# A change to a kernel

A Trainium2 kernel in Tile for eight cores. Each change is traced through the code before it is run; then its result is given, and at the end why.

## The inputs

From the reference program:

~~~python
kernel_name = 'mk_seq_preln_d1_jaxref_r4_785af5'
~~~

The reference program's inputs, by name, type and shape, before any split over the cores:

~~~text
L0_attn_x: bfloat16 [32, 512, 256]
L0_attn_Wq: bfloat16 [256, 256]
L0_attn_Wk: bfloat16 [256, 256]
L0_attn_Wv: bfloat16 [256, 256]
L0_attn_Wu: bfloat16 [256, 256]
L0_attn_bu: bfloat16 [256]
L0_ffn_W_r: bfloat16 [256, 256]
L0_ffn_W_k: bfloat16 [256, 256]
L0_ffn_W_v: bfloat16 [256, 256]
L0_ffn_mu_r: bfloat16 [256]
L0_ffn_mu_k: bfloat16 [256]
~~~

## The kernel

This version passes the check below.

~~~python
import numpy as np
from concourse import bass, mybir
BF = mybir.dt.bfloat16
F32 = mybir.dt.float32
ACT = mybir.ActivationFunctionType
ALU = mybir.AluOpType
NB = 4
T = 512
C = 256
NCORES = 8
def input_shard_spec():
    return {"L0_attn_x": (("core_a", "core_b", "hbm"), None, None)}
def _np_bf16(a):
    return a.astype(mybir.dt.np(BF))
def kernel(tc, ins, outs):
    nc = tc.nc
    x_d = ins["L0_attn_x"]
    out_d = outs[0]
    half = 128
    theta = (1.0 / 10000.0 ** (np.arange(half, dtype=np.float32) / np.float32(half))).astype(np.float32)
    ang = theta[:, None] * np.arange(T, dtype=np.float32)[None, :]
    cs_np = np.stack([np.cos(ang), np.sin(ang)], axis=1).astype(np.float32)
    cs_d = nc.inline_tensor(_np_bf16(cs_np.reshape(128, 2 * T)), name="rope_cs")
    id_d = nc.inline_tensor(_np_bf16(np.eye(128, dtype=np.float32)), name="ident")
    ET = mybir.EngineType
    from contextlib import ExitStack
    with ExitStack() as es:
        const = es.enter_context(tc.tile_pool(name="const", bufs=1))
        wk = es.enter_context(tc.tile_pool(name="wk", bufs=2))
        wkp = es.enter_context(tc.tile_pool(name="wkp", bufs=10))
        ps_s = es.enter_context(tc.tile_pool(name="ps_s", bufs=3, space=bass.MemoryType.PSUM))
        ps_av = es.enter_context(tc.tile_pool(name="ps_av", bufs=1, space=bass.MemoryType.PSUM))
        ps_m = es.enter_context(tc.tile_pool(name="ps_m", bufs=1, space=bass.MemoryType.PSUM))
        every = const.tile([128, 2 * NB, NCORES, 2 * C], BF, name="every")
        cc_ = es.enter_context(tc.collective(replica_groups=[list(range(8))], shared_outs=[every[:]], sems=2 * NB))
        es.enter_context(tc.manual_schedule(engines={ET.PE, ET.Activation, ET.DVE, ET.Pool, ET.SP}))
        def mt(shape, dt, name):
            return ps_m.tile(shape, dt, tag="m", name=name)
        def st_(shape, dt, name):
            return ps_s.tile(shape, dt, tag="s", name=name)
        xt = [const.tile([128, 4, C], BF, name=f"x{b}") for b in range(NB)]
        ident = const.tile([128, 128], BF, name="identb")
        cs = const.tile([128, 2, T], BF, name="cs")
        def load_x(b, t0, t1):
            nc.sync.dma_start(out=xt[b][:, t0:t1, :],
                              in_=x_d[b, 128 * t0:128 * t1].rearrange("(a p) c -> p a c", p=128))
        def load_w(name, perm, eng):
            w = const.tile([128, 2, C], BF, name="w_" + name)
            src = ins[name]
            pat = "(p a) c -> p a c" if perm else "(a p) c -> p a c"
            eng.dma_start(out=w[:], in_=src[:, :].rearrange(pat, a=2))
            return w
        load_x(0, 0, 2)
        w_q = load_w("L0_attn_Wq", True, nc.scalar)
        nc.scalar.dma_start(out=ident[:], in_=id_d[:, :])
        w_k = load_w("L0_attn_Wk", True, nc.scalar)
        load_x(0, 2, 4)
        nc.sync.dma_start(out=cs[:].rearrange("p a t -> p (a t)"), in_=cs_d[:, :])
        w_v = load_w("L0_attn_Wv", False, nc.sync)
        mhalf = const.tile([128, 4], F32, name="mhalf")
        nc.gpsimd.memset(mhalf[:], -0.5)
        qk = [const.tile([128, 4, 2, T], BF, name=f"qk{i}") for i in range(2)]
        va = [const.tile([128, 4, 16, 17], BF, name=f"va{i}") for i in range(2)]
        nc.vector.memset(qk[0][:].rearrange("p a b t -> p (a b t)").bitcast(F32), 0.0)
        nc.gpsimd.memset(va[0][:, :, :, 16:17], 1.0)
        late = {}
        def late_loads():
            for b in range(1, NB):
                load_x(b, 0, 4)
            late["w_u"] = load_w("L0_attn_Wu", False, nc.sync)
            late["wf_r"] = load_w("L0_ffn_W_r", False, nc.sync)
            late["wf_k"] = load_w("L0_ffn_W_k", False, nc.sync)
            late["wf_v"] = load_w("L0_ffn_W_v", False, nc.sync)
            mu = const.tile([128, 2, 2], F32, name="mu")
            nc.gpsimd.dma_start(out=mu[:, 0, :], in_=ins["L0_ffn_mu_r"][:].rearrange("(a p) -> p a", p=128))
            nc.gpsimd.dma_start(out=mu[:, 1, :], in_=ins["L0_ffn_mu_k"][:].rearrange("(a p) -> p a", p=128))
            bu = const.tile([128, C], F32, name="bu")
            nc.gpsimd.dma_start(out=bu[:], in_=ins["L0_attn_bu"][:].unsqueeze(0).broadcast_to([128, C]))
            nc.gpsimd.memset(qk[1][:].rearrange("p a b t -> p (a b t)").bitcast(F32), 0.0)
            nc.gpsimd.memset(va[1][:, :, :, 16:17], 1.0)
            late["mu"], late["bu"] = mu, bu
        def transpose_w(w, p):
            for cc in range(2):
                for dd in range(2):
                    nc.tensor.transpose(p[:, cc, dd * 128:(dd + 1) * 128], w[:, dd, cc * 128:(cc + 1) * 128], ident[:])
        def wt_tile(name):
            return const.tile([128, 2, C], BF, name="wt_" + name)
        ffw = {}
        def ffn_u():
            p = mt([128, 2, C], BF, "pw")
            transpose_w(late["w_u"], p)
            ffw["u"] = wt_tile("u")
            nc.vector.tensor_copy(ffw["u"][:], p[:])
        def ffn_plain(key):
            p = mt([128, 2, C], BF, "pw")
            transpose_w(late["wf_" + key], p)
            ffw[key] = wt_tile("f" + key)
            nc.vector.tensor_copy(ffw[key][:], p[:])
        def ffn_v():
            p = mt([128, 2, C], BF, "pw")
            transpose_w(late["wf_v"], p)
            ffw["v"] = wt_tile("v2")
            nc.vector.tensor_scalar_mul(ffw["v"][:], p[:], 0.5)
        def ln_stats(src, n):
            st = wk.tile([128, n, 6], F32, tag=f"st{n}", name="st")
            mv = wk.tile([128, n, 2], F32, tag=f"mv{n}", name="mv")
            rs = wk.tile([128, n], F32, tag=f"rs{n}", name="rs")
            for i in range(n):
                nc.vector.bn_stats(out=st[:, i, :], in_=src[:, i, :])
            for i in range(n):
                nc.vector.bn_aggr(out=mv[:, i, :], in_=st[:, i, :])
            nc.gpsimd.tensor_scalar(out=rs[:], in0=mv[:, :, 1], scalar1=1e-5, scalar2=None, op0=ALU.add)
            nc.gpsimd.tensor_tensor(out=rs[:], in0=rs[:], in1=mhalf[:, :n], op=ALU.pow)
            return mv, rs
        def ln_apply(src, n, out, mv, rs):
            for i in range(n):
                nc.vector.tensor_scalar(out=out[:, i, :], in0=src[:, i, :], scalar1=mv[:, i, 0:1],
                                        scalar2=rs[:, i:i + 1], op0=ALU.subtract, op1=ALU.mult)
        state = {}
        xnT = [None] * NB
        xb = [None] * NB
        def pre_stats(b):
            state["mv"] = ln_stats(xt[b], 4)
        def pre_apply(b):
            xn = wk.tile([128, 4, C], BF, tag="xn", name="xn")
            state["xn"] = xn
            ln_apply(xt[b], 4, xn, *state["mv"])
            pre_xb(b)
        def pre_xb(b):
            xb[b] = wk.tile([128, 4, C], F32, tag="xb", name="xb")
            for t in range(4):
                nc.gpsimd.tensor_tensor(out=xb[b][:, t, :], in0=xt[b][:, t, :], in1=late["bu"][:], op=ALU.add)
        def pre_xnT(b):
            xn = state["xn"]
            p = mt([128, 2, T], BF, "pxt")
            for cc in range(2):
                for t in range(4):
                    nc.tensor.transpose(p[:, cc, t * 128:(t + 1) * 128], xn[:, t, cc * 128:(cc + 1) * 128], ident[:])
            xnT[b] = wk.tile([128, 2, T], BF, tag="xnT", name="xnT")
            nc.vector.tensor_copy(xnT[b][:], p[:])
        def proj(b, w_i, e, p, t0, t1):
            wt = (wt_q, wt_k)[w_i]
            wtv = wt[:].rearrange("p a (e d) -> p a e d", e=2)
            for cc in range(2):
                nc.tensor.matmul(p, lhsT=wtv[:, cc, e, :], rhs=xnT[b][:, cc, t0:t1], start=(cc == 0), stop=(cc == 1))
        def pre_proj(b, w_i, e):
            if e == 0:
                state[("tt", w_i)] = wk.tile([128, 4, T], BF, tag="ropet", name="ropet")
            p = mt([128, T], F32, "pqk")
            proj(b, w_i, e, p[:], 0, T)
            eo = wk.tile([128, T], BF, tag="eo", name="eo")
            nc.vector.tensor_copy(eo[:], p[:])
            nc.vector.tensor_tensor(out=state[("tt", w_i)][:, 2 * e:2 * e + 2, :],
                                    in0=eo[:].unsqueeze(1).broadcast_to([128, 2, T]), in1=cs[:], op=ALU.mult)
        def rope(b, w0, w1, eng_re, eng_im, tt, t0, t1, tag, q2=None):
            n = t1 - t0
            pool = wk if tag == "f" else const
            re = pool.tile([128, w1 - w0, n], BF, tag="re" + tag, name="re")
            im = pool.tile([128, w1 - w0, n], BF, tag="im" + tag, name="im")
            eng_re.tensor_tensor(out=re[:], in0=tt[:, :, 0, :], in1=tt[:, :, 3, :], op=ALU.subtract)
            eng_im.tensor_tensor(out=im[:], in0=tt[:, :, 1, :], in1=tt[:, :, 2, :], op=ALU.add)
            for g in range(4):
                for r, (t_, q_) in enumerate(((re, nc.sync), (im, q2 or nc.sync))):
                    q_.dma_start(out=qk[b % 2][r:128:4, g, w0:w1, t0:t1], in_=t_[32 * g:32 * g + 32, :, :])
        def pre_v(b, tp, p=None, eng=None):
            if p is None:
                p = mt([128, 2, C], F32, "pv")
            for t in range(2):
                tok = (2 * tp + t) * 128
                for cc in range(2):
                    nc.tensor.matmul(p[:, t, :], lhsT=xnT[b][:, cc, tok:tok + 128], rhs=wt_v[:, cc, :],
                                     start=(cc == 0), stop=(cc == 1))
            if eng is None:
                nc.vector.tensor_copy(va[b % 2][:, 2 * tp:2 * tp + 2, :, 0:16],
                                      p[:].rearrange("p t (h d) -> p t h d", d=16))
            else:
                nc.scalar.copy(va[b % 2][:, 2 * tp:2 * tp + 2, :, 0:16],
                               p[:].rearrange("p t (h d) -> p t h d", d=16))
        x2T = [None] * NB
        def post_at(u):
            at = state[("attn", u)]
            p = mt([128, 2, 256], BF, "pat")
            for cc in range(2):
                for t in range(2):
                    nc.tensor.transpose(p[:, cc, t * 128:(t + 1) * 128], at[:, t, cc * 128:(cc + 1) * 128], ident[:])
            atT = wk.tile([128, 2, 256], BF, tag="atT", name="atT")
            nc.vector.tensor_copy(atT[:], p[:])
            state[("atT", u)] = atT
        def post_wu(u):
            b, qh = divmod(u, 2)
            atT = state[("atT", u)]
            p2 = mt([128, 2, C], F32, "pwu")
            for t in range(2):
                for cc in range(2):
                    nc.tensor.matmul(p2[:, t, :], lhsT=atT[:, cc, t * 128:(t + 1) * 128], rhs=ffw["u"][:, cc, :],
                                     start=(cc == 0), stop=(cc == 1))
            x1 = wk.tile([128, 2, C], F32, tag="x1", name="x1")
            nc.vector.tensor_tensor(out=x1[:], in0=p2[:], in1=xb[b][:, 2 * qh:2 * qh + 2, :], op=ALU.add)
            state[("x1", u)] = x1
            state["mv2"] = ln_stats(x1, 2)
        def post_apply(u):
            x2n = wk.tile([128, 2, C], BF, tag="x2n", name="x2n")
            ln_apply(state[("x1", u)], 2, x2n, *state["mv2"])
            state["x2n"] = x2n
        def post_x2T(u):
            b, qh = divmod(u, 2)
            x2n = state["x2n"]
            p = mt([128, 2, 256], BF, "px2")
            for cc in range(2):
                for t in range(2):
                    nc.tensor.transpose(p[:, cc, t * 128:(t + 1) * 128], x2n[:, t, cc * 128:(cc + 1) * 128], ident[:])
            if qh == 0:
                x2T[b] = wk.tile([128, 2, 2 + T], BF, tag="x2T", name="x2T")
                nc.vector.memset(x2T[b][:, :, 0:2], 0.0)
            o = 2 + 256 * qh
            xx = x2T[b]
            nc.vector.tensor_copy(xx[:, :, o:o + 256], p[:])
            dx = wk.tile([128, 2, 256], BF, tag="dx", name="dx")
            state["dx"] = dx
            nc.gpsimd.tensor_tensor(out=dx[:], in0=xx[:, :, o:o + 256], in1=xx[:, :, o - 1:o + 255], op=ALU.subtract)
            xk = wk.tile([128, 2, 256], BF, tag="xk", name="xk")
            xr = wk.tile([128, 2, 256], BF, tag="xr", name="xr")
            state[("xk", u)], state[("xr", u)] = xk, xr
            for cc in range(2):
                nc.gpsimd.tensor_scalar(out=xr[:, cc, :], in0=dx[:, cc, :], scalar1=late["mu"][:, 0, cc:cc + 1],
                                        scalar2=None, op0=ALU.mult)
            nc.gpsimd.tensor_tensor(out=xr[:], in0=xr[:], in1=xx[:, :, o - 1:o + 255], op=ALU.add)
        def post_xk(u):
            b, qh = divmod(u, 2)
            o = 2 + 256 * qh
            dx, xx, xk = state["dx"], x2T[b], state[("xk", u)]
            for cc in range(2):
                nc.vector.scalar_tensor_tensor(out=xk[:, cc, :], in0=dx[:, cc, :], scalar=late["mu"][:, 1, cc:cc + 1],
                                               in1=xx[:, cc, o - 1:o + 255], op0=ALU.mult, op1=ALU.add)
        def post_k(u):
            xk = state[("xk", u)]
            p = mt([128, 2, 256], F32, "pk")
            for f in range(2):
                for cc in range(2):
                    nc.tensor.matmul(p[:, f, :], lhsT=ffw["k"][:, cc, f * 128:(f + 1) * 128],
                                     rhs=xk[:, cc, :], start=(cc == 0), stop=(cc == 1))
            ks = wk.tile([128, 2, 256], BF, tag="ks", name="ks")
            rk = wk.tile([128, 2, 256], BF, tag="rk", name="rk")
            nc.vector.tensor_scalar_max(rk[:], p[:], 0.0)
            nc.vector.tensor_tensor(out=ks[:], in0=rk[:], in1=rk[:], op=ALU.mult)
            state[("ks", u)] = ks
        def post_r(u):
            xr = state[("xr", u)]
            p2 = mt([128, 2, C], F32, "pr")
            for t in range(2):
                for cc in range(2):
                    nc.tensor.matmul(p2[:, t, :], lhsT=xr[:, cc, 128 * t:128 * t + 128], rhs=ffw["r"][:, cc, :],
                                     start=(cc == 0), stop=(cc == 1))
            state["pr"] = p2
        def post_tanh(u):
            th = wk.tile([128, 2, C], F32, tag="th", name="th")
            nc.scalar.activation(th[:], state["pr"][:], ACT.Tanh, scale=0.5)
            state[("th", u)] = th
        def post_v2(u):
            b, qh = divmod(u, 2)
            ks, th, x1 = state[("ks", u)], state[("th", u)], state[("x1", u)]
            p = mt([128, 2, C], F32, "pv2")
            for t in range(2):
                for f in range(2):
                    nc.tensor.matmul(p[:, t, :], lhsT=ks[:, f, t * 128:(t + 1) * 128], rhs=ffw["v"][:, f, :],
                                     start=(f == 0), stop=(f == 1))
            o = wk.tile([128, 2, C], F32, tag="o", name="o")
            nc.vector.scalar_tensor_tensor(out=o[:], in0=th[:], scalar=1.0, in1=p[:], op0=ALU.add, op1=ALU.mult)
            y = wk.tile([128, 2 * C], BF, tag="y", name="y")
            nc.vector.tensor_tensor(out=y[:], in0=o[:].rearrange("p a c -> p (a c)"),
                                    in1=x1[:].rearrange("p a c -> p (a c)"), op=ALU.add)
            cc_.remote_dma_broadcast_einops(every[:, u], y[:], remote_sem=cc_.sems[u], repeat="R p f -> S p R f")
        def store(u):
            b, qh = divmod(u, 2)
            cc_.wait_inc(cc_.sems[u], 16, acquire=[every[:, u]])
            for t in range(2):
                o0 = qh * 256 + t * 128
                nc.sync.dma_start(
                    out=out_d[:, o0:o0 + 128, :].rearrange("(r b) p c -> b p r c", b=NB)[b],
                    in_=every[:, u, :, t * C:(t + 1) * C])
        NSLOT = 8 * 2 * NB
        order = [(g, kp) for g in range(4) for kp in range(2)]
        order0 = [(g, kp) for kp in range(2) for g in range(4)]
        def gk(k):
            return order0[k] if k < 8 else order[k % 8]
        s_tiles = {}
        p_tiles = {}
        def emit_S(k):
            u, i = divmod(k, 8)
            b, qh = divmod(u, 2)
            g, kp = gk(k)
            tl = [st_([128, 2, 2, 256], F32, "s") for _ in range(2)]
            for kl in range(2):
                for j in range(4):
                    kc = 2 * kp + kl
                    nc.tensor.matmul(tl[j // 2][:, j % 2, kl, :],
                                     lhsT=qk[b % 2][32 * j:32 * j + 32, g, 1, kc * 128:(kc + 1) * 128],
                                     rhs=qk[b % 2][32 * j:32 * j + 32, g, 0, qh * 256:(qh + 1) * 256],
                                     start=(kl == 0), stop=(kl == 1), skip_group_check=True)
            s_tiles[k] = tl
        def emit_exp(k, h):
            p = wkp.tile([128, 2, 2, 256], BF, tag="p", name="p")
            nc.scalar.activation(p[:], s_tiles[k][h][:], ACT.Exp, scale=0.25)
            p_tiles[(k, h)] = p
        def emit_AV(k, hh):
            u, i = divmod(k, 8)
            b, qh = divmod(u, 2)
            g, kp = gk(k)
            if (g % 2, kp, hh) == (0, 0, 0):
                state["av"] = ps_av.tile([128, 2, 8, 17], F32, tag="av", name="av")
                if g == 0:
                    state[("attn", u)] = wk.tile([128, 2, C], BF, tag="attn", name="attn")
            av = state["av"]
            p = p_tiles.pop((k, hh))
            for jj in range(2):
                j = 2 * hh + jj
                for kl in range(2):
                    for t in range(2):
                        first = (g % 2, kp, j, kl, t) == (0, 0, 0, 0, 0)
                        last = (g % 2, kp, j, kl, t) == (1, 1, 3, 1, 1)
                        nc.tensor.matmul(av[:, t, 4 * (g % 2) + j, :], lhsT=p[:, jj, kl, t * 128:(t + 1) * 128],
                                         rhs=va[b % 2][:, 2 * kp + kl, 4 * g + j, :], start=first, stop=last,
                                         skip_group_check=True)
            if (g % 2, kp, hh) == (1, 1, 1):
                rc = wk.tile([128, 2, 8, 1], F32, tag="rc", name="rc")
                nc.vector.reciprocal(rc[:], av[:, :, :, 16:17])
                hb = (g // 2) * 128
                nc.vector.tensor_tensor(
                    out=state[("attn", u)][:, :, hb:hb + 128].rearrange("p t (h d) -> p t h d", d=16),
                    in0=av[:, :, :, 0:16], in1=rc[:].broadcast_to([128, 2, 8, 16]), op=ALU.mult)
        av_plan = {k: ([], [(k - 1, 1), (k, 0)]) for k in range(NSLOT + 1)}
        for k in range(4, NSLOT + 1, 4):
            av_plan[k] = ([(k - 1, 1)], [(k, 0)] if k < NSLOT else [])
        av_plan.update({0: ([], [(0, 0)]), 1: ([], [(0, 1), (1, 0)]), 2: ([], [(1, 1)]), 3: ([], []), 4: ([], [(4, 0)]),
                        5: ([], [(4, 1), (5, 0)]), 6: ([(5, 1)], [(2, 0), (2, 1)]),
                        7: ([], [(3, 0), (3, 1), (6, 0)]), 8: ([(6, 1), (7, 0), (7, 1)], [(8, 0)])})
        jobs = {}
        def at(k, pos, fn):
            jobs.setdefault((k, pos), []).append(fn)
        def run(k, pos):
            for f in jobs.get((k, pos), []):
                f()
        for u in range(2 * NB):
            k0 = 8 * (u + 1)
            at(k0 + 1, "a", lambda u=u: post_at(u))
            at(k0 + 2, "a", lambda u=u: post_wu(u))
            at(k0 + 3, "c", lambda u=u: post_apply(u))
            at(k0 + 4, "a", lambda u=u: post_x2T(u))
            at(k0 + 5, "c", lambda u=u: post_xk(u))
            at(k0 + 6, "a", lambda u=u: post_k(u))
            at(k0 + 7, "a", lambda u=u: post_r(u))
            at(k0 + 7, "t", lambda u=u: post_tanh(u))
            at(k0 + 8, "b", lambda u=u: post_v2(u))
            at(k0 + 11, "b", lambda u=u: store(u))
        at(0, "b", late_loads)
        at(4, "a", ffn_u)
        at(5, "a", lambda: ffn_plain("k"))
        at(6, "a", lambda: ffn_plain("r"))
        at(7, "b", ffn_v)
        at(5, "b", lambda: pre_xb(0))
        for b in range(1, NB):
            k0 = 16 * (b - 1)
            d = 3 if b == 1 else 0
            at(k0 + d, "c", lambda b=b: pre_stats(b))
            at(k0 + 1 + d, "c", lambda b=b: pre_apply(b))
            at(k0 + 3 + d, "b", lambda b=b: pre_xnT(b))
            at(k0 + 4 + d, "b", lambda b=b: pre_proj(b, 0, 0))
            at(k0 + 5 + d, "b", lambda b=b: pre_proj(b, 0, 1))
            at(k0 + 5 + d, "b", lambda b=b: rope(b, 0, 1, nc.gpsimd, nc.gpsimd, state[("tt", 0)][:].unsqueeze(1), 0, T, "f"))
            at(k0 + 7 + d, "b", lambda b=b: pre_proj(b, 1, 0))
            at(k0 + 8 + d, "a", lambda b=b: pre_proj(b, 1, 1))
            at(k0 + 8 + d, "b", lambda b=b: rope(b, 1, 2, nc.gpsimd, nc.vector, state[("tt", 1)][:].unsqueeze(1), 0, T, "f"))
            at(k0 + 11, "b", lambda b=b: pre_v(b, 0))
            at(k0 + 13, "a", lambda b=b: pre_v(b, 1))
        pq = st_([128, 2, C], BF, "pwq")
        transpose_w(w_q, pq)
        wt_q = wt_tile("q")
        nc.scalar.copy(wt_q[:], pq[:])
        pk_ = st_([128, 2, C], BF, "pwk")
        transpose_w(w_k, pk_)
        wt_k = wt_tile("k")
        nc.scalar.copy(wt_k[:], pk_[:])
        wt_v = wt_tile("v")
        xnT[0] = wk.tile([128, 2, T], BF, tag="xnT", name="xnT")
        xn0 = wk.tile([128, 4, C], BF, tag="xn", name="xn")
        mvs = [ln_stats(xt[0][:, 2 * h:2 * h + 2, :], 2) for h in range(2)]
        def half_xnT(h):
            ln_apply(xt[0][:, 2 * h:2 * h + 2, :], 2, xn0[:, 2 * h:2 * h + 2, :], *mvs[h])
            p = mt([128, 2, 256], BF, "pxt")
            for cc in range(2):
                for t in range(2):
                    nc.tensor.transpose(p[:, cc, t * 128:(t + 1) * 128], xn0[:, 2 * h + t, cc * 128:(cc + 1) * 128], ident[:])
            nc.vector.tensor_copy(xnT[0][:, :, 256 * h:256 * h + 256], p[:])
        def half_proj(h, w_i, alloc, tt):
            for e in range(2):
                pp = alloc([128, 256], F32, "pqk")
                proj(0, w_i, e, pp[:], 256 * h, 256 * h + 256)
                nc.vector.tensor_tensor(out=tt[:, 2 * e:2 * e + 2, :], in0=pp[:].unsqueeze(1).broadcast_to([128, 2, 256]),
                                        in1=cs[:, :, 256 * h:256 * h + 256], op=ALU.mult)
        def second_half(w_i):
            tt = const.tile([128, 1, 4, 256], BF, tag="tth1", name="tth1")
            half_proj(1, w_i, mt, tt[:, 0])
            rope(0, w_i, w_i + 1, nc.vector, nc.vector, tt, 256, 512, "h1")
        half_xnT(0)
        tt0 = const.tile([128, 2, 4, 256], BF, name="tth0")
        half_proj(0, 0, st_, tt0[:, 0])
        half_proj(0, 1, st_, tt0[:, 1])
        rope(0, 0, 2, nc.vector, nc.vector, tt0, 0, 256, "h0", q2=nc.scalar)
        pv = mt([128, 2, C], BF, "pwv")
        transpose_w(w_v, pv)
        nc.scalar.copy(wt_v[:], pv[:])
        pre_v(0, 0, eng=nc.scalar)
        emit_S(0)
        emit_exp(0, 0)
        emit_exp(0, 1)
        half_xnT(1)
        at(0, "a", lambda: second_half(1))
        at(1, "a", lambda: second_half(0))
        at(2, "a", lambda: pre_v(0, 1))
        for k in range(NSLOT + 12):
            if k + 1 < NSLOT:
                emit_S(k + 1)
                emit_exp(k + 1, 0)
            pa, pb = av_plan.get(k, ([], []))
            for w in pa:
                emit_AV(*w)
            run(k, "c")
            run(k, "a")
            for w in pb:
                emit_AV(*w)
            run(k, "b")
            run(k, "t")
            if k + 1 < NSLOT:
                emit_exp(k + 1, 1)
~~~

## The check

Each version is built for the chip and then run in the instruction-level simulator with its race detector on. The run must end, and the outputs must be finite and agree with the reference within bounds. A version can fail by a data race, a semaphore race, a deadlock, NaN or inf, wrong values, a read of memory that it has not written, or a refusal by the build. The simulator fills memory that was never written with NaN and refuses most reads of bytes that still belong to an earlier tile. Tile gives a tile its slot at its first write; tiles of one tag take their slots in the order in which the code first writes them, while other ready work may be reordered; a deadlock over slots is found when the kernel is built.

## Change 1, to the kernel above

~~~diff
--- before.py
+++ after.py
@@ -109,7 +109,7 @@
                 nc.vector.bn_stats(out=st[:, i, :], in_=src[:, i, :])
             for i in range(n):
                 nc.vector.bn_aggr(out=mv[:, i, :], in_=st[:, i, :])
-            nc.gpsimd.tensor_scalar(out=rs[:], in0=mv[:, :, 1], scalar1=1e-5, scalar2=None, op0=ALU.add)
+            nc.vector.tensor_scalar(out=rs[:], in0=mv[:, :, 1], scalar1=1e-5, scalar2=None, op0=ALU.add)
             nc.gpsimd.tensor_tensor(out=rs[:], in0=rs[:], in1=mhalf[:, :n], op=ALU.pow)
             return mv, rs
         def ln_apply(src, n, out, mv, rs):
@@ -125,10 +125,10 @@
             xn = wk.tile([128, 4, C], BF, tag="xn", name="xn")
             state["xn"] = xn
             ln_apply(xt[b], 4, xn, *state["mv"])
-            pre_xb(b)
-        def pre_xb(b):
-            xb[b] = wk.tile([128, 4, C], F32, tag="xb", name="xb")
-            for t in range(4):
+        def pre_xb(b, t0):
+            if t0 == 0:
+                xb[b] = wk.tile([128, 4, C], F32, tag="xb", name="xb")
+            for t in range(t0, t0 + 2):
                 nc.gpsimd.tensor_tensor(out=xb[b][:, t, :], in0=xt[b][:, t, :], in1=late["bu"][:], op=ALU.add)
         def pre_xnT(b):
             xn = state["xn"]
@@ -328,12 +328,9 @@
                 nc.vector.tensor_tensor(
                     out=state[("attn", u)][:, :, hb:hb + 128].rearrange("p t (h d) -> p t h d", d=16),
                     in0=av[:, :, :, 0:16], in1=rc[:].broadcast_to([128, 2, 8, 16]), op=ALU.mult)
-        av_plan = {k: ([], [(k - 1, 1), (k, 0)]) for k in range(NSLOT + 1)}
-        for k in range(4, NSLOT + 1, 4):
-            av_plan[k] = ([(k - 1, 1)], [(k, 0)] if k < NSLOT else [])
-        av_plan.update({0: ([], [(0, 0)]), 1: ([], [(0, 1), (1, 0)]), 2: ([], [(1, 1)]), 3: ([], []), 4: ([], [(4, 0)]),
-                        5: ([], [(4, 1), (5, 0)]), 6: ([(5, 1)], [(2, 0), (2, 1)]),
-                        7: ([], [(3, 0), (3, 1), (6, 0)]), 8: ([(6, 1), (7, 0), (7, 1)], [(8, 0)])})
+        av_plan = {k: [(k - 1, 0), (k - 1, 1)] for k in range(1, NSLOT + 1)}
+        for k, src in ((3, ()), (4, ()), (5, (4,)), (6, (5,)), (7, (2, 3)), (8, (6, 7))):
+            av_plan[k] = [(i, h) for i in src for h in range(2)]
         jobs = {}
         def at(k, pos, fn):
             jobs.setdefault((k, pos), []).append(fn)
@@ -344,20 +341,21 @@
             k0 = 8 * (u + 1)
             at(k0 + 1, "a", lambda u=u: post_at(u))
             at(k0 + 2, "a", lambda u=u: post_wu(u))
-            at(k0 + 3, "c", lambda u=u: post_apply(u))
-            at(k0 + 4, "a", lambda u=u: post_x2T(u))
-            at(k0 + 5, "c", lambda u=u: post_xk(u))
-            at(k0 + 6, "a", lambda u=u: post_k(u))
-            at(k0 + 7, "a", lambda u=u: post_r(u))
-            at(k0 + 7, "t", lambda u=u: post_tanh(u))
-            at(k0 + 8, "b", lambda u=u: post_v2(u))
-            at(k0 + 11, "b", lambda u=u: store(u))
+            at(k0 + 4, "c", lambda u=u: post_apply(u))
+            at(k0 + 5, "a", lambda u=u: post_x2T(u))
+            at(k0 + 6, "c", lambda u=u: post_xk(u))
+            at(k0 + 7, "a", lambda u=u: post_k(u))
+            at(k0 + 8, "a", lambda u=u: post_r(u))
+            at(k0 + 8, "t", lambda u=u: post_tanh(u))
+            at(k0 + 9, "b", lambda u=u: post_v2(u))
+            at(k0 + 12, "b", lambda u=u: store(u))
         at(0, "b", late_loads)
         at(4, "a", ffn_u)
         at(5, "a", lambda: ffn_plain("k"))
         at(6, "a", lambda: ffn_plain("r"))
         at(7, "b", ffn_v)
-        at(5, "b", lambda: pre_xb(0))
+        at(5, "b", lambda: pre_xb(0, 0))
+        at(6, "b", lambda: pre_xb(0, 2))
         for b in range(1, NB):
             k0 = 16 * (b - 1)
             d = 3 if b == 1 else 0
@@ -365,13 +363,15 @@
             at(k0 + 1 + d, "c", lambda b=b: pre_apply(b))
             at(k0 + 3 + d, "b", lambda b=b: pre_xnT(b))
             at(k0 + 4 + d, "b", lambda b=b: pre_proj(b, 0, 0))
-            at(k0 + 5 + d, "b", lambda b=b: pre_proj(b, 0, 1))
-            at(k0 + 5 + d, "b", lambda b=b: rope(b, 0, 1, nc.gpsimd, nc.gpsimd, state[("tt", 0)][:].unsqueeze(1), 0, T, "f"))
-            at(k0 + 7 + d, "b", lambda b=b: pre_proj(b, 1, 0))
-            at(k0 + 8 + d, "a", lambda b=b: pre_proj(b, 1, 1))
-            at(k0 + 8 + d, "b", lambda b=b: rope(b, 1, 2, nc.gpsimd, nc.vector, state[("tt", 1)][:].unsqueeze(1), 0, T, "f"))
+            at(k0 + 6 + d, "b", lambda b=b: pre_proj(b, 0, 1))
+            at(k0 + 6 + d, "b", lambda b=b: rope(b, 0, 1, nc.gpsimd, nc.gpsimd, state[("tt", 0)][:].unsqueeze(1), 0, T, "f"))
+            at(k0 + 8 + d, "b", lambda b=b: pre_proj(b, 1, 0))
+            at(k0 + 9 + d, "b" if d else "a", lambda b=b: pre_proj(b, 1, 1))
+            at(k0 + 9 + d, "b", lambda b=b: rope(b, 1, 2, nc.gpsimd, nc.vector, state[("tt", 1)][:].unsqueeze(1), 0, T, "f"))
             at(k0 + 11, "b", lambda b=b: pre_v(b, 0))
-            at(k0 + 13, "a", lambda b=b: pre_v(b, 1))
+            at(k0 + 14, "a", lambda b=b: pre_v(b, 1))
+            at(k0 + 12, "c", lambda b=b: pre_xb(b, 0))
+            at(k0 + 14, "c", lambda b=b: pre_xb(b, 2))
         pq = st_([128, 2, C], BF, "pwq")
         transpose_w(w_q, pq)
         wt_q = wt_tile("q")
@@ -417,16 +417,13 @@
         at(0, "a", lambda: second_half(1))
         at(1, "a", lambda: second_half(0))
         at(2, "a", lambda: pre_v(0, 1))
-        for k in range(NSLOT + 12):
+        for k in range(NSLOT + 14):
             if k + 1 < NSLOT:
                 emit_S(k + 1)
                 emit_exp(k + 1, 0)
-            pa, pb = av_plan.get(k, ([], []))
-            for w in pa:
-                emit_AV(*w)
             run(k, "c")
             run(k, "a")
-            for w in pb:
+            for w in av_plan.get(k, ()):
                 emit_AV(*w)
             run(k, "b")
             run(k, "t")
~~~

### Trace

1. Diff in order.
 - `ln_stats`: the `+1e-5` into `rs` moves from Pool to DVE (tags `rs2`, `rs4`).
 - `pre_xb` takes `t0` and fills half of `xb` (tag `xb`, 2 slots); `pre_apply` no longer calls it.
 - `av_plan` becomes one list per k, run after "a" (tags `p`, 10 slots, and `av`, 1 PSUM bank).
 - The post jobs from `post_apply` on move one k later; `pre_xb(0, …)` runs at 5b and 6b.
 - The pre jobs of b = 1..3 move (tags `m`, `ropet`, `eo`; `qk`, `va`), and `pre_xb(b, …)` lands at k0+12c and k0+14c.
 - The loop runs to `NSLOT + 14`; the early AV list is removed.

2. `nc.vector.tensor_scalar(out=rs[:], in0=mv[:, :, 1], …)` takes one SBUF fp32 input with step 2 and an immediate, then writes `[128, n]` fp32; all of that is legal on VectorE. The Trainium skill's VectorE page warns that DRAIN does not make a same-engine read-after-write safe, and `bn_aggr` writes `mv` just before. `mv` and `rs` are pool tiles, so Tile records the dependency and generates the semaphore, both here and for Pool's `pow`, which reads `rs` and `mhalf` (memset early). In the prologue the two `ln_stats` calls fill exactly the two slots of `rs2`, and both tiles live until `half_xnT(1)`. The next n=2 call is `post_wu(0)` at k=10. Closed.

3. Is every `xb` half written before it is read? b=0: 5b allocates and writes t=0,1; 6b writes t=2,3. `post_wu(0)` at k=10 reads 0:2, and `post_wu(1)` at k=18 reads 2:4. `late["bu"]` is set at 0b. b=1: written at 12c and 14c, read at 26 and 34. b=2: written at 28c and 30c in the slot of `xb[0]`, last read at 18; read at 42 and 50. b=3: written at 44c and 46c in the slot of `xb[1]`, last read at 34. The `if t0 == 0` branch runs first each time, so no half meets an unset name.

4. AV order. For k<8, `order0` gives slots 0..7 = (0,0),(1,0),(2,0),(3,0),(0,1),(1,1),(2,1),(3,1). The plan executes slot 0 at k=1, 1 at 2, none at 3 and 4, then 4 at 5, 5 at 6, 2 and 3 at 7, 6 and 7 at 8. The `av` group for g 0,1 opens at slot 0 and closes at slot 5 h=1; the second opens at slot 2 and closes at slot 7. No interleaving of groups falls in the one bank. `start` is only on the first matmul, so later columns find their written bits clear and overwrite, and kp=1 adds; this is the first idiom in the Trainium skill's PSUM page. The new `av` tile at slot 2 waits for the normalisation emitted at k=6. From k=9 on the plan is slot k-1; the last is k=64 with slot 63. Every slot appears once, so each `p_tiles.pop` finds its tile.

5. Does tag `p` overflow 10 slots? Live tiles: after k=0, 4; k=1, 5 then 3 then 4; k=2, 5, 3, 4; k=3, 6; k=4, 8; k=5, `exp(6,0)` makes 9, AV(4) leaves 7, then 8; k=6, `exp(7,0)` 9, then 7, 8; k=7, `exp(8,0)` 9, AV(2),(3) leave 5, then 6; k=8, 7 then 3. Peak is 9.
 Tiles of slots 2 and 3 outlive younger ones, so a strict rotation would make `exp(7,0)` want the slot of p(2,0), freed only at k=7 behind `emit_S(8)`, which needs the s tile read by `exp(7,0)`: a cycle. But slots come from a free pool, not from a fixed rotation. At `exp(7,0)` the slots of AV(0), AV(1) and AV(4) are already released in earlier code, so no wait points forward. That is the closest access in the diff, and the free pool closes it.

6. Score tiles: S(k+1) takes s tiles 2k+2 and 2k+3, needing tiles 2k-1 and 2k, read by `exp(k-1,1)` and `exp(k,0)`. Both are emitted in earlier iterations. The waits point backward for every k, 0 through 62.

7. Tag `m` has one slot, and `pr` is held from `post_r` ("a") to `post_tanh` ("t") at k = 16, 24, …, 72. Does another `m` tile open between? At k=24 "b" `pre_proj(2,1,0)` does; at 40 "b" `pre_proj(3,1,0)` does. PE then waits for tanh. On ACT, tanh comes after `exp(25,0)`, which needs S(25), already ahead on PE; tanh also needs a `th` slot, whose tile of two units earlier was consumed by an earlier `post_v2`. Nothing tanh needs comes after the projection on PE, so the wait ends. At k=16 no `m` job follows `post_r(0)`.

8. Same-k order. 7b: `ffn_v`, then `pre_proj(1,0,0)`. 9b: projection before rope. 11b: `pre_proj(1,1,0)`, then `pre_v(1,0)`. 12b: projection before rope. 25a: `post_at(2)`, then `pre_proj(2,1,1)`, its rope at 25b. Each rope follows both e halves of its `ropet` tile.

9. First and last uses of `qk` and `va`. b=1: rope ends at 12b, S(16) is at k=15; `pre_v` at 11b and 14a, AV(16) at 17. b=2: ropes at 22b and 25b, after S(15) at k=14 and before S(32) at 31; `pre_v` at 27b and 30a, after AV(15) at 16 and before AV(32) at 33. b=3: ropes at 38 and 41 before S(48) at 47; `pre_v` at 43 and 46 before AV(48) at 49, with AV(31) done at 32. `xnT[2]` at 19b replaces `xnT[0]`, last read at k=2; `xnT[3]` at 35b replaces `xnT[1]`, last read at 14a.

10. Post chain for unit u: normalisation at k0, `post_at` k0+1, wu +2, apply +4c, x2T +5a, xk +6c, k +7, r +8a, tanh +8t, v2 +9b. `state["mv2"]`, `"x2n"` and `"dx"` are read before the next unit rewrites them 8 later. `x1(u)` is read at k0+9, and `x1(u+2)` comes at k0+18. Weights: u ready at 4, k at 5, r at 6, v at 7b, first used at 10, 15, 16 and 17. For u=7, v2 is at 73 and store at 76; the loop's last k is 77, so all eight stores run. SP's `wait_inc` for u sits after the send at k0+9 on every core, and each unit keeps its own semaphore.

11. Weighing: no read precedes its write, the accumulation groups stay whole, and every slot wait can be met. The riskiest new access is `exp(7,0)` taking a `p` slot while slots 2 and 3 are still held; the peak of 9 against `bufs=10` and the free pool close it. The forecast is a pass, with a slot deadlock as the residual risk.

Verdict before the run: it passes the check (chance of passing: 85 in 100).

### Result

The version passed the check.

## Why change 1 passed

A near version failed with a semaphore race:

~~~text
concourse.bass_interp.WorkerRaceCondition: Worker process crashed during simulation: 1 (exit code 1), 2 (exit code 1), 4 (exit code 1), 5 (exit code 1), 6 (exit code 1)
Worker 1 raised bass_rust.SemaphoreRace: Pool (I-5657) clears semaphore 108:collective_7_88 from 12 to 0 but is not ordered after these increments of it, which may then land after it:
core 0 (I-3177) (incremented it to 2)
core 3 (I-3177) (incremented it to 4)
core 5 (I-3177) (incremented it to 6)
core 7 (I-3177) (incremented it to 8)
core 4 (I-3177) (incremented it to 10)
core 1 (I-3177) (incremented it to 12)
(The other workers' errors are in this exception's `raised`, and on stderr.)
~~~

From that version to this one:

~~~diff
--- before.py
+++ after.py
@@ -418,5 +418,5 @@
         at(1, "a", lambda: second_half(0))
         at(2, "a", lambda: pre_v(0, 1))
-        for k in range(NSLOT + 12):
+        for k in range(NSLOT + 14):
             if k + 1 < NSLOT:
                 emit_S(k + 1)
~~~

The place that could most easily have broken is the end of the loop. The change moves `store` to `at(k0 + 12, "b", …)`, so unit 7 (k0 = 64) stores at k = 76. `post_v2(7)` sends at 73.

The near version ends with `range(NSLOT + 12)`, that is 76 trips with last k = 75. It never runs `store(7)`, so neither `cc_.wait_inc(cc_.sems[7], 16, acquire=[every[:, 7]])` nor unit 7's output DMAs exist. The broadcast is a push: each of eight senders adds 2, 16 in all. Every announced count is waited for at kernel end, but this one was not announced. Pool therefore clears the semaphore without an order after the peers' increments. The message shows six increments, to 12 of 16, before the clear. Likely the semaphore named is `sems[7]`; the message does not map it.

`range(NSLOT + 14)` makes 77 the last k, so all eight stores run. The starting kernel stored unit 7 at 64 + 11 = 75, its own last trip, so 12 sufficed there. The rule comes from the code's counts, the message, and the tool's end-of-kernel wait for announced counts. Wrong output from the missing store is not run.

On a chip. No chip run of this version is shown, and a pass in the simulator leaves that open.

The trace in hindsight. Step 10 decided it: store at 76, last k 77, "all eight stores run".

False words there: "SP's `wait_inc` for u sits after the send". By default the call executes nothing and holds no engine; it declares the count, and the output DMAs that read `every[:, u]` wait for it.

Step 2: "both tiles live until `half_xnT(1)`" is false, because `mvs[0]` is last read in `half_xnT(0)`; only `mvs[1]` lives that long.

Step 6 is loose at k = 0: there is no `exp(-1,1)`, and the tile before S(0)'s two is the last `pqk` tile of `half_proj(0, 1, st_, …)`, read by DVE in the prologue; that wait still points backward.

These counts recount correctly: 9 live `p` tiles against 10, `xb` reads at 26, 34, 42 and 50.

Step 5 rested on the free pool rather than strict rotation; the result settles that no deadlock arises there. The last step named that slot as riskiest, not the loop's end.

To carry over. When a change shifts scheduled jobs later in a loop, compare the last job's index with the loop's last trip. A dropped `wait_inc` leaves peers' increments unannounced, and the clear at the end is then unordered.
